# A change to a kernel

A Trainium2 kernel in raw Bass. Each change is traced through the code before it is run; then its result is given, and at the end why.

## The inputs

From the reference program:

~~~python
kernel_name = 'mk_gps_d1_gnn_r8_4ab911'
~~~

The reference program's inputs, by name, type and shape:

~~~text
x: float32 [1250, 1024]
src: int32 [20000]
dst: int32 [20000]
L0_gnn_W: float32 [1024, 1024]
L0_gnn_a: float32 [1, 2048]
L0_mix_proj_mat: float32 [64, 128]
L0_mix_wq: float32 [1024, 1024]
L0_mix_bq: float32 [1024]
L0_mix_wk: float32 [1024, 1024]
L0_mix_bk: float32 [1024]
L0_mix_wv: float32 [1024, 1024]
L0_mix_bv: float32 [1024]
L0_mix_wo: float32 [1024, 1024]
L0_mix_bo: float32 [1024]
L0_mix_ln1_g: float32 [1024]
L0_mix_ln1_b: float32 [1024]
L0_mix_w1: float32 [1024, 512]
L0_mix_b1: float32 [512]
L0_mix_w2: float32 [512, 1024]
L0_mix_b2: float32 [1024]
L0_mix_ln2_g: float32 [1024]
L0_mix_ln2_b: float32 [1024]
L0_ffn_w_gate: float32 [512, 1024]
L0_ffn_w_up: float32 [512, 1024]
L0_ffn_w_down: float32 [1024, 512]
~~~

## The kernel

This version passes the check below. Parts that the changes do not touch are left out, as marked.

~~~python
from contextlib import ExitStack
import concourse.bass as bass
from concourse import mybir
ALU = mybir.AluOpType
ACT = mybir.ActivationFunctionType
AX = mybir.AxisListType
F32 = mybir.dt.float32
F32R = mybir.dt.float32r
BF16 = mybir.dt.bfloat16
FP16 = mybir.dt.float16
I32 = mybir.dt.int32
U16 = mybir.dt.uint16
N, D = 1250, 1024
# ... lines 14 to 23 left out
HEADS, DH, KMAP = 16, 64, 128
# ... lines 25 to 29 left out
MAGIC = 12582912.0
# ... lines 31 to 37 left out
class Core:
# ... lines 39 to 51 left out
    def wait_x(self, engine, i, slot):
        engine.wait_ge(self.x_loaded[slot], self.x_base + MOVED + MOVED // 2 * (i - slot))
# ... lines 54 to 67 left out
    def wo_lo(self, dve, k):
        hi, lo = self.wo_parts(k)
        dve.wait_ge(self.wo_hi_ready, k + 1)
        dve.tensor_tensor(lo, self.raw[:, k % RAW, :], f32(hi), ALU.subtract).then_inc(self.wo_lo_ready, 1)
# ... lines 72 to 74 left out
    def attention_lo(self, dve, i):
        dve.wait_ge(self.at_hi_ready, i + 1)
        dve.tensor_tensor(self.at_lo[i % 2][:], self.at_in[:, i % 2], f32(self.at_hi[i % 2][:]), ALU.subtract).then_inc(self.at_lo_ready, 1)
    def passed(self, engine):
        engine.sem_inc(self.waits_passed, 1)
# ... lines 80 to 90 left out
def count_and_second_norm(core):
    nc, inp = core.nc, core.inp
    x2_hi, x2_lo = core.x2_hi, core.x2_lo
    with ExitStack() as ctx:
# ... lines 95 to 156 left out
        def groups_of(engine, t, registers):
            engine.reg_load(list(registers), span_i[0:1, :, t:t + 1].rearrange("p a t -> p (a t)"))
            return (engine.snap(registers[0], min_val=0, max_val=CHUNKS - 1), engine.snap(registers[1], min_val=1, max_val=CHUNKS))
# ... lines 160 to 178 left out
        def _(pool):
# ... lines 180 to 196 left out
            def inverse_root(at, mean_sq, rstd):
                pool.tensor_tensor(rstd[:], mean_sq[:], minus_half[:], ALU.pow).then_inc(s_rstd, 1)
                pool.wait_ge(s_rstd, at + 1)
                for n in range(2):
# ... lines 201 to 204 left out
                    pool.tensor_scalar(core.tmp[:], core.root[:], -0.5, 1.5, ALU.mult, ALU.add).then_inc(s_rstd, 1)
# ... lines 206 to 209 left out
            pool.tensor_scalar(core.var[:], core.var[:], 1.0 / D, 0.0, ALU.mult, ALU.add).then_inc(s_rstd, 1)
            pool.wait_ge(s_rstd, 1)
            pool.tensor_scalar(mean_sq[:], core.var[:], LN_EPS, 0.0, ALU.add, ALU.add).then_inc(s_rstd, 1)
# ... lines 213 to 219 left out
            pool.tensor_scalar(var2[:], var2[:], LN_EPS, 0.0, ALU.add, ALU.add).then_inc(s_rstd, 1)
# ... lines 221 to 225 left out
        def _(act):
            def first_stats(i):
                col = slice(i, i + 1)
# ... lines 229 to 236 left out
            def keep_counts(t):
# ... lines 238 to 240 left out
                for n, (a, w) in enumerate(THIRDS):
                    last = act.activation(kept(t)[:, a:a + w], p_cnt[0:T, t % 2, n, 0:w], ACT.Copy)
                last.then_inc(s_kept, 1)
            def normalise(i):
                col = slice(i, i + 1)
# ... lines 246 to 279 left out
        def _(dve):
# ... lines 281 to 307 left out
            chain(dve.tensor_scalar(span[:, 0:1], span[:, 0:1], float(CHUNKS), float(CHUNKS - 1), ALU.add, ALU.min))
            chain(dve.tensor_scalar(hit[:, 2], tab[:, 2], float(CHUNKS + 1), None, ALU.add))
            chain(dve.tensor_tensor(hit[:, 1], hit[:, 0], hit[:, 2], ALU.mult))
            chain(dve.tensor_reduce(span[:, 2:3], hit[:, 1], AX.X, ALU.max))
            chain(dve.tensor_scalar(span[:, 3:4], span[:, 0:1], 1.0, None, ALU.add))
# ... lines 313 to 317 left out
            def keep_lo(i):
                dve.wait_ge(s_hi, i + 1)
                cols = slice(i * T, (i + 1) * T)
                dve.tensor_tensor(x2_lo[:, :, cols], x2[:, i % 2], f32(x2_hi[:, :, cols]), ALU.subtract).then_inc(s_lo, 1)
            with dve.register("chunks_done") as done, dve.register("first_chunk") as r0, dve.register("past_chunk") as r1:
# ... lines 323 to 346 left out
                dve.tensor_tensor(core.mix_lo[VALUE][:], core.mix_in[VALUE][:], f32(core.mix_hi[VALUE][:]),
                                  ALU.subtract).then_inc(core.mix_lo_ready[VALUE], 1)
        @block.tensor
        def _(pe):
# ... lines 351 to 381 left out
            with pe.register("chunks_done") as done, pe.register("first_chunk") as r0, pe.register("past_chunk") as r1:
                pe.reg_mov(done, 0)
                def count_tile(t):
                    if t >= 2:
                        pe.wait_ge(s_kept, t - 1)
                    for n, (a, w) in enumerate(THIRDS):
                        pe.matmul(p_cnt[0:T, t % 2, n, 0:w], zeros[:], zero_rows[:, 0:w], start=True, stop=False)
                    first, past = groups_of(pe, t, (r0, r1))
                    with pe.Fori(first, past, HOT):
                        before = pe.snap(done, min_val=0, max_val=NT * (CHUNKS + HOT))
                        for j in range(HOT):
                            pe.wait_ge(s_hot, before + j + 1)
                            for n, (a, w) in enumerate(THIRDS):
# ... lines 395 to 397 left out
                    for n, (a, w) in enumerate(THIRDS):
# ... lines 399 to 407 left out
def node_features(core):
# ... lines 409 to 413 left out
    with ExitStack() as ctx:
# ... lines 415 to 454 left out
        def piece(n):
            which, part = divmod(n, 4)
            weight = inp[("L0_ffn_w_gate", "L0_ffn_w_up", "L0_ffn_w_down")[which]]
            rows = D * 128 // weight.shape[1]
            return weight[part * rows:(part + 1) * rows, :].rearrange("(a p) n -> p a n", p=128)
# ... lines 460 to 469 left out
        def _(pool):
            def load_piece(n):
                pool.dma_start(in_slot(n), piece(n % PIECES)).then_inc(s_f[n % 2], 16)
            def store_piece(n):
                pool.wait_ge(s_wk, n + 1)
                which, part = divmod(n, 4)
                pool.dma_start(core.ternary_dram[which][:, part * D:(part + 1) * D], turned[:, n % 2, :]).then_inc(s_tst[n % 2], 16)
# ... lines 477 to 496 left out
        def _(act):
            def normalise(i):
                core.wait_x(act, i, i % 2)
                col = slice(i, i + 1)
# ... lines 501 to 536 left out
        def _(dve):
            def keep_xt_lo(i):
                dve.wait_ge(s_thi, i + 1)
                dve.tensor_tensor(xt_lo[i % 2].rearrange("p (a k) t -> p a (k t)", a=2), p_tr[:, :, 0:4 * T],
                                  f32(xt_hi[i % 2]).rearrange("p (a k) t -> p a (k t)", a=2),
                                  ALU.subtract).then_inc(s_tlo, 1)
            def keep_h(i):
                dve.wait_ge(s_hhi, i + 1)
                dve.tensor_tensor(h_lo[:, i:i + 1, 0:D].rearrange("p a (b n) -> p (a b) n", b=2), p_h[0:T, i % 2],
                                  f32(h_hi[:, i:i + 1, 0:D]).rearrange("p a (b n) -> p (a b) n", b=2), ALU.subtract)
                for n, dot in enumerate((core.al, core.ar)):
# ... lines 548 to 554 left out
            def ternary_piece(n):
# ... lines 556 to 564 left out
                dve.tensor_tensor(ternary[:, n % 3, :], ternary[:, n % 3, :], below[:], ALU.subtract).then_inc(s_tern, 1)
            keep_xt_lo(0)
            dve.wait_ge(s_a, MOVED)
            for i in range(1, NT + 1):
                if i < NT:
                    keep_xt_lo(i)
                if i == 5:
                    dve.wait_ge(s_tot, 1)
                    dve.tensor_reduce(w_scale[:], p_tot[:, 0:PIECES].rearrange("p (w q) -> p w q", w=3), AX.X, ALU.add).then_inc(s_sc, 1)
# ... lines 574 to 582 left out
        def _(pe):
# ... lines 584 to 591 left out
            def products(i):
# ... lines 593 to 596 left out
                for n in range(2):
                    if n < len(turns):
                        turn(turns[n])
                    cols = slice(n * 512, (n + 1) * 512)
                    for k in range(K8):
                        for m, (left, right) in enumerate(((xt_lo, w_hi), (xt_hi, w_lo), (xt_hi, w_hi))):
                            last = pe.matmul(p_h[0:T, i % 2, n, :], left[i % 2][:, k, :], right[:, k, cols],
# ... lines 604 to 625 left out
def attend_over_edges(core):
# ... lines 627 to 629 left out
    with ExitStack() as ctx:
# ... lines 631 to 695 left out
        def _(pool):
            def weights_lo(i):
                pool.wait_ge(s_ahi, parts_of(i))
                pool.tensor_tensor(a_lo[:, i % 2], z[:, i % 2], f32(a_hi[:, i % 2]), ALU.subtract).then_inc(s_alo, 1)
            def add_b2(i):
                core.wait_x(pool, i, i % 2)
                pool.tensor_tensor(x_in[:, i % 2, :], x_in[:, i % 2, :], b2[:], ALU.add).then_inc(s_xb, 1)
            def add_x(i):
# ... lines 704 to 707 left out
                pool.tensor_tensor(gnn[:, i % 2, :], high[:].rearrange("p a n -> p (a n)")[:, 0:D], x_in[:, i % 2, :],
                                   ALU.add).then_inc(s_gnn, 1)
# ... lines 710 to 759 left out
        def _(dve):
            def scores(n):
# ... lines 762 to 767 left out
                dve.tensor_tensor(here, al_all[:, i * T:(i + 1) * T].rearrange("p (a s) -> p a s", a=1).to_broadcast([T, w, T]),
                                  core.ar[:, first:past].rearrange("p (d a) -> p d a", a=1).to_broadcast([T, w, T]),
                                  ALU.add).then_inc(s_z, 1)
# ... lines 771 to 778 left out
            def first_weights_lo(n):
                i, first, past = PARTS[n]
                dve.wait_ge(s_ahi, n + 1)
                dve.tensor_tensor(a_lo[:, i, first:past], z[:, i, first:past], f32(a_hi[:, i, first:past]),
                                  ALU.subtract).then_inc(s_alo, 1)
            def elu_parts(i):
                dve.wait_ge(s_o, i + 1)
                dve.wait_ge(s_hp, i)
                dve.tensor_scalar(rsum[:, 0:1], p_o[0:T, i % 2, 2, D - 2 * H_COLS:D - 2 * H_COLS + 1], GNN_EPS, None,
                                  ALU.add).then_inc(s_rs, 1)
# ... lines 789 to 792 left out
            def elu_sum(i):
                dve.wait_ge(s_em, i + 1)
                dve.wait_ge(s_hp, i + 1)
                dve.scalar_tensor_tensor(high[:], low[:], -1.0, high[:], ALU.add, ALU.add).then_inc(s_elu, 1)
# ... lines 797 to 813 left out
        def _(pe):
# ... lines 815 to 821 left out
            def products(part):
                i, first, past = PARTS[part]
                pe.wait_ge(s_alo, part + 1)
# ... lines 825 to 827 left out
                for n in range(3):
                    cols = slice(n * H_COLS, (n + 1) * H_COLS)
                    for d in range(first, past):
                        for m, (left, right) in enumerate(((a_lo, h_hi), (a_hi, h_lo), (a_hi, h_hi))):
                            last = pe.matmul(p_o[0:T, i % 2, n, 0:H_COLS], left[:, i % 2, d, :], right[:, d, cols],
# ... lines 833 to 835 left out
            for part in range(len(PARTS)):
                if part == 2:
                    pe.wait_ge(s_alk, 2)
                products(part)
VALUE, KEY, QUERY = 0, 1, 2
MIX_WEIGHTS = ["L0_mix_wv", "L0_mix_wk", "L0_mix_wq"]
COLUMNS = ["L0_mix_ln1_g", "L0_mix_ln1_b", "L0_mix_bk", "L0_mix_bv", "L0_mix_bq", "L0_mix_ln2_g", "L0_mix_ln2_b",
           "L0_mix_b1"]
COLUMN_AT = {name: slice(n * K8, n * K8 + (FF // 128 if name == "L0_mix_b1" else K8)) for n, name in enumerate(COLUMNS)}
COLUMN_COUNT = COLUMN_AT["L0_mix_b1"].stop
STEPS = 5
CHUNK = 2 * T
V_GROUPS = [(0, 3), (3, 3), (6, 4)]
def linear_attention(core):
    nc, inp = core.nc, core.inp
    x2_hi, x2_lo = core.x2_hi, core.x2_lo
    with ExitStack() as ctx:
        def sb(name, shape, dt=F32):
            return ctx.enter_context(nc.sbuf_tensor(name, shape, dt))
        def ps(name, shape):
            return ctx.enter_context(nc.psum_tensor(name, shape, F32))
        w_in, w_hi, w_lo = core.mix_in, core.mix_hi, core.mix_lo
        gnn_w_in, gnn_w_hi, gnn_w_lo = w_in, core.w_hi, core.w_lo
        bias = [core.cols[:, COLUMN_AT[f"L0_mix_b{n}"]] for n in "vkq"]
        proj = sb("proj", [128, 2, KMAP])
        proj_hi = sb("proj_hi", [128, 2, KMAP], F32R)
        proj_lo = sb("proj_lo", [128, 2, KMAP], F32R)
        half_pi = sb("half_pi", [128, 1])
        k_hi = sb("k_hi", [128, N], F32R)
        k_lo = sb("k_lo", [128, N], F32R)
        q_hi = sb("q_hi", [128, N], F32R)
        q_lo = sb("q_lo", [128, N], F32R)
        v_t = sb("v_t", [128, N])
        v_hi = sb("v_hi", [T, NT, 128], F32R)
        v_lo = sb("v_lo", [T, NT, 128], F32R)
        whole = sb("whole_turns", [128, 2, 512])
        part = sb("part_turn", [128, 2, 512])
        away = whole
        cs = sb("cos_sin", [128, 2, 1024])
        cs_hi = sb("cos_sin_hi", [128, 2, 1024], F32R)
        cs_lo = sb("cos_sin_lo", [128, 2, 1024], F32R)
        kv_t = sb("kv_t", [128, 4, 128])
        kv_hi = sb("kv_hi", [128, 4, 128], F32R)
        kv_lo = sb("kv_lo", [128, 4, 128], F32R)
        attn_t = core.attn_t
        p_w = ps("p_w", [128, 3, 512])
        p_p = ps("p_p", [128, 2, 512])
        p_kv = ps("p_kv", [128, 512])
        p_at = ps("p_at", [128, 512])
        p_tr = ps("p_tr5", [128, 4, 128])
        s_w, s_whi, s_wlo = core.mix_loaded, core.mix_hi_ready, core.mix_lo_ready
        s_zero = core.sem("zeros_written5")
        s_proj = core.sem("projection_loaded")
        s_prep = core.sem("projection_step")
        s_prod = core.sem("third_product_done")
        s_kqhi = core.sem("key_or_query_hi_kept")
        s_klo = core.sem("keys_kept")
        s_qlo = core.sem("queries_kept")
        s_vt = core.sem("values_kept")
        s_tr = core.sem("transposes_done5")
        s_trhi = core.sem("transposed_hi_kept")
        s_trlo = core.sem("transposed_kept")
        s_p = core.sem("phases_in_psum")
        s_whole = core.sem("whole_turns_ready")
        s_part = core.sem("part_turns_ready")
        s_away = core.sem("part_turns_abs_ready")
        s_cs = core.sem("cos_sin_ready")
        s_cshi = core.sem("cos_sin_hi_ready")
        s_cslo = [core.sem(f"cos_sin_lo_ready{i}") for i in range(2)]
        s_added = core.sem("step_added_to_kv")
        s_kvt = core.sem("kv_copied")
        s_at = core.sem("attention_in_psum")
        s_atk = core.sem("attention_kept")
        s_st = core.attention_stored
        s_gw = [core.sem(f"gnn_w_loaded{i}") for i in range(3)]
        s_gwhi = core.sem("gnn_w_hi_ready")
        s_gwlo = core.sem("gnn_w_lo_ready")
        block = ctx.enter_context(nc.Block())
        def done(j, k):
            return 2 * STEPS * j + k + 1
        def slot_free(engine, sem, j, k):
            if isinstance(j, int) and j == 0 and k < 2:
                return
            engine.wait_ge(sem, 2 * STEPS * j + k - 1)
        def lo_done(j, k):
            return STEPS * j + k // 2 + 1
        def keys_view(buf, slot):
            return buf[0:T, slot].rearrange("p (i h c m) -> p i h c m", i=2, h=2, c=2)
        def step_view(buf, k, c):
            if k < STEPS:
                return buf[0:T, k % 2].rearrange("p (i c m) -> p i c m", i=4, c=2)[:, :, c, :]
            return buf[:, k % 2, 0:4 * CHUNK].rearrange("p (h c t) -> p h c t", h=2, c=2)[:, :, c, :]
        def flat(buf, k):
            return buf[0:T, k % 2, 0:512] if k < STEPS else buf[:, k % 2, 0:2 * CHUNK]
        def rows(buf, k):
            if k < STEPS:
                return flat(buf, k).rearrange("p (i m) -> p i m", i=4)
            return flat(buf, k).rearrange("p (h t) -> p h t", h=2)
        def full(buf, k):
            return buf[0:T, k % 2, :] if k < STEPS else buf[:, k % 2, 0:4 * CHUNK]
        @block.sync
        def _(sp):
            sp.wait_ge(s_zero, 1)
            for h in range(2):
                sp.dma_start(proj[h * DH:(h + 1) * DH, h, :], inp["L0_mix_proj_mat"]).then_inc(s_proj, 16)
            for p in range(2):
                sp.wait_ge(core.counts_stored[p], MOVED * NT // 2)
                core.load_x(sp, p, p)
            def store(j):
                sp.wait_ge(s_atk, STEPS * j + STEPS)
                sp.dma_start(core.attn_dram[bass.ds(j * 128, 128), :], attn_t[:]).then_inc(s_st, 16)
            with sp.Fori(0, PAIRS - 1) as j:
                for which in (KEY, VALUE, QUERY):
                    sp.wait_ge(s_wlo[which], j + 1)
                    core.load_mix(sp, which, j + 1)
                store(j)
            for k in range(K8):
                if k < 3:
                    sp.wait_ge(s_wlo[k], PAIRS)
                else:
                    sp.wait_ge(s_gwlo, k - 2)
                sp.dma_start(gnn_w_in[k % 3][:].rearrange("p k n -> p (k n)"), inp["L0_gnn_W"][k * 128:(k + 1) * 128, :]
                             ).then_inc(s_gw[k % 3], 16)
            store(PAIRS - 1)
        @block.gpsimd
        def _(pool):
            pool.memset(proj[:], 0.0).then_inc(s_zero, 1)
            pool.memset(half_pi[:], HALF_PI).then_inc(s_zero, 1)
            pool.memset(f32(kv_hi[:]), 0.0).then_inc(s_zero, 1)
            pool.memset(f32(kv_lo[:]), 0.0).then_inc(s_zero, 1)
            def split_lo(which, j):
                pool.wait_ge(s_whi[which], j + 1)
                pool.tensor_tensor(w_lo[which][:], w_in[which][:], f32(w_hi[which][:]), ALU.subtract).then_inc(s_wlo[which], 1)
            def keep_lo(j, k):
                pool.wait_ge(s_cshi, done(j, k))
                pool.tensor_tensor(full(cs_lo, k), full(cs, k), f32(full(cs_hi, k)), ALU.subtract).then_inc(s_cslo[0], 1)
            pool.wait_ge(s_proj, 32)
            pool.tensor_scalar(proj[:], proj[:], 1.0 / (DH ** 0.5 * 2 * 3.141592653589793), None, ALU.mult).then_inc(s_prep, 1)
            pool.wait_ge(s_prep, 1)
            pool.tensor_copy(proj_hi[:], proj[:]).then_inc(s_prep, 1)
            pool.wait_ge(s_prep, 2)
            pool.tensor_tensor(proj_lo[:], proj[:], f32(proj_hi[:]), ALU.subtract).then_inc(s_prep, 1)
            def pair(j, more):
                keep_lo(j, 0)
                if more:
                    split_lo(KEY, j + 1)
                keep_lo(j, 2)
                if more:
                    split_lo(VALUE, j + 1)
                keep_lo(j, 4)
                if more:
                    split_lo(QUERY, j + 1)
                keep_lo(j, 6)
                keep_lo(j, 8)
            with pool.Fori(0, PAIRS - 1) as j:
                pair(j, True)
            pair(PAIRS - 1, False)
        @block.scalar
        def _(act):
            def split_hi(which, j):
                act.wait_ge(s_w[which], 16 * j + 16)
                act.activation(w_hi[which][:], w_in[which][:], ACT.Copy).then_inc(s_whi[which], 1)
            def keep_run(which, j, n):
                a, w = THIRDS[n]
                act.wait_ge(s_prod, 9 * j + 3 * which + n + 1)
                core.passed(act)
                out = (v_t, k_hi, q_hi)[which]
# ... lines 1003 to 1008 left out
            def keep_kv(j):
                act.wait_ge(s_tr, 4 * j + 4)
                for h in range(2):
                    last = act.activation(kv_hi[:, 2 * h:2 * h + 2, h * DH:(h + 1) * DH],
                                          p_tr[:, 2 * h:2 * h + 2, h * DH:(h + 1) * DH], ACT.Copy, scale=1.0 / KMAP)
                last.then_inc(s_trhi, 1)
            def cos_sin(j, k):
                act.wait_ge(s_part, done(j, k))
                if not (isinstance(j, int) and j == 0 and k < 2):
                    act.wait_ge(s_cslo[k % 2], lo_done(j, k) - 1)
                act.activation(step_view(cs, k, 1), rows(part, k), ACT.Sin, scale=TWO_PI)
                act.wait_ge(s_away, done(j, k))
                act.activation(step_view(cs, k, 0), rows(away, k), ACT.Sin, scale=TWO_PI,
                               bias=half_pi[0:T if k < STEPS else 128, :]).then_inc(s_cs, 1)
                act.wait_ge(s_cs, done(j, k))
                if k < 2:
                    if not (isinstance(j, int) and j == 0):
                        act.wait_ge(s_at, STEPS * j + k - 1)
                elif k < STEPS + 2:
                    act.wait_ge(s_added, STEPS * j + k - 1)
                else:
                    act.wait_ge(s_at, STEPS * j + k - 1 - STEPS)
# ... lines 1031 to 1036 left out
            def keep_attention(j, c):
                act.wait_ge(s_at, STEPS * j + c + 1)
                act.activation(attn_t[:, c * CHUNK:(c + 1) * CHUNK], p_at[:, 0:CHUNK], ACT.Copy).then_inc(s_atk, 1)
# ... lines 1040 to 1048 left out
            def pair(j, more):
                keep_run(QUERY, j, 0)
                if more:
                    split_hi(KEY, j + 1)
                cos_sin(j, 2)
                keep_run(QUERY, j, 1)
                if more:
                    split_hi(VALUE, j + 1)
                cos_sin(j, 3)
                keep_run(QUERY, j, 2)
                cos_sin(j, 4)
                if more:
                    keep_run(VALUE, j + 1, 0)
                    split_hi(QUERY, j + 1)
                cos_sin(j, 5)
                if more:
                    keep_run(VALUE, j + 1, 1)
                cos_sin(j, 6)
                if not more:
                    gnn_w_high(0)
                keep_kv(j)
                if more:
                    keep_run(VALUE, j + 1, 2)
                act.wait_ge(s_st, 16 * j)
                keep_attention(j, 0)
                cos_sin(j, 7)
                if more:
                    keep_run(KEY, j + 1, 0)
                    keep_v(j + 1, 0)
                else:
                    gnn_w_high(1)
                    gnn_w_high(2)
                keep_attention(j, 1)
                cos_sin(j, 8)
                if more:
                    keep_run(KEY, j + 1, 1)
                    keep_v(j + 1, 1)
                else:
                    gnn_w_high(3)
                    gnn_w_high(4)
                keep_attention(j, 2)
                cos_sin(j, 9)
                if more:
                    keep_v(j + 1, 2)
                else:
                    gnn_w_high(5)
                keep_attention(j, 3)
                if more:
                    cos_sin(j + 1, 0)
                    keep_run(KEY, j + 1, 2)
                else:
                    gnn_w_high(6)
                keep_attention(j, 4)
                if more:
                    cos_sin(j + 1, 1)
                else:
                    gnn_w_high(7)
            with act.Fori(0, PAIRS - 1) as j:
                pair(j, True)
            pair(PAIRS - 1, False)
        @block.vector
        def _(dve):
            def keep_run(which, j, n):
                a, w = THIRDS[n]
                dve.wait_ge(s_kqhi, 6 * j + (3 if which == QUERY else 0) + n + 1)
                hi, lo, s = (k_hi, k_lo, s_klo) if which == KEY else (q_hi, q_lo, s_qlo)
                dve.scalar_tensor_tensor(lo[:, a:a + w], p_w[:, n, 0:w], bias[which][:, bass.ds(j, 1)], f32(hi[:, a:a + w]),
                                         ALU.add, ALU.subtract).then_inc(s, 1)
            def keep_v(j, group):
                first, count = V_GROUPS[group]
                dve.wait_ge(s_trhi, 4 * j + group + 1)
                dve.tensor_tensor(v_lo[:, first:first + count, :], p_tr[0:T, 0:count, :],
                                  f32(v_hi[:, first:first + count, :]), ALU.subtract).then_inc(s_trlo, 1)
            def keep_kv(j):
                dve.wait_ge(s_trhi, 4 * j + 4)
                for h in range(2):
                    block_h = (slice(None), slice(2 * h, 2 * h + 2), slice(h * DH, (h + 1) * DH))
                    last = dve.scalar_tensor_tensor(kv_lo[block_h], p_tr[block_h], 1.0 / KMAP, f32(kv_hi[block_h]),
                                                    ALU.mult, ALU.subtract)
                last.then_inc(s_trlo, 1)
            def phases(j, k):
                dve.wait_ge(s_p, done(j, k))
                slot_free(dve, s_cs, j, k)
                dve.tensor_scalar(flat(whole, k), flat(p_p, k), MAGIC, -MAGIC, ALU.add, ALU.add).then_inc(s_whole, 1)
                dve.wait_ge(s_whole, done(j, k))
                dve.tensor_tensor(flat(part, k), flat(p_p, k), flat(whole, k), ALU.subtract).then_inc(s_part, 1)
                dve.wait_ge(s_part, done(j, k))
                dve.scalar_tensor_tensor(flat(away, k), flat(part, k), -1.0, flat(part, k), ALU.mult, ALU.min).then_inc(s_away, 1)
            def keep_lo(j, k):
                dve.wait_ge(s_cshi, done(j, k))
                dve.tensor_tensor(full(cs_lo, k), full(cs, k), f32(full(cs_hi, k)), ALU.subtract).then_inc(s_cslo[1], 1)
            def gnn_w_low(k):
                dve.wait_ge(s_gwhi, k + 1)
                dve.tensor_tensor(gnn_w_lo[:, k, :], gnn_w_in[k % 3][:].rearrange("p k n -> p (k n)"), f32(gnn_w_hi[:, k, :]),
                                  ALU.subtract).then_inc(s_gwlo, 1)
            def copy_kv(j):
                dve.wait_ge(s_added, STEPS * (j + 1))
                dve.tensor_copy(kv_t[:], p_kv[:].rearrange("p (b m) -> p b m", b=4)).then_inc(s_kvt, 1)
            for which in (KEY, QUERY):
                dve.wait_ge(s_whi[which], 1)
                dve.tensor_tensor(w_lo[which][:], w_in[which][:], f32(w_hi[which][:]), ALU.subtract).then_inc(s_wlo[which], 1)
            for n in range(3):
                keep_run(KEY, 0, n)
            dve.wait_ge(s_zero, 4)
            for group in range(3):
                keep_v(0, group)
            phases(0, 0)
            phases(0, 1)
            def pair(j, more):
                keep_run(QUERY, j, 0)
                keep_lo(j, 1)
                phases(j, 2)
                keep_run(QUERY, j, 1)
                phases(j, 3)
                keep_run(QUERY, j, 2)
                keep_lo(j, 3)
                phases(j, 4)
                phases(j, 5)
                phases(j, 6)
                copy_kv(j)
                keep_lo(j, 5)
                keep_kv(j)
                phases(j, 7)
                if more:
                    keep_run(KEY, j + 1, 0)
                    keep_v(j + 1, 0)
                else:
                    gnn_w_low(0)
                keep_lo(j, 7)
                phases(j, 8)
                if more:
                    keep_run(KEY, j + 1, 1)
                    keep_v(j + 1, 1)
                else:
                    gnn_w_low(1)
                    gnn_w_low(2)
                phases(j, 9)
                if more:
                    keep_v(j + 1, 2)
                else:
                    gnn_w_low(3)
                    gnn_w_low(4)
                keep_lo(j, 9)
                if more:
                    phases(j + 1, 0)
                    keep_run(KEY, j + 1, 2)
                    phases(j + 1, 1)
                else:
                    for k in range(5, K8):
                        gnn_w_low(k)
            with dve.Fori(0, PAIRS - 1) as j:
                pair(j, True)
            pair(PAIRS - 1, False)
        @block.tensor
        def _(pe):
            def product(which, j, n, first=0, past=K8):
                a, w = THIRDS[n]
                if first == 0:
                    pe.wait_ge(s_wlo[which], j + 1)
                for k in range(first, past):
                    for m, (left, right) in enumerate(((w_lo, x2_hi), (w_hi, x2_lo), (w_hi, x2_hi))):
                        last = pe.matmul(p_w[:, n, 0:w], left[which][:, k, :], right[:, k, a:a + w],
                                         start=(k == 0 and m == 0), stop=(k == K8 - 1 and m == 2))
                if past == K8:
                    last.then_inc(s_prod, 1)
            def value_run(j, n, first=0, past=K8):
                if first == 0:
                    pe.wait_ge(s_qlo, 3 * j - 2 + n)
                product(VALUE, j, n, first, past)
            def key_run(j, n, first=0, past=K8):
                if first == 0:
                    pe.wait_ge(s_vt, 3 * j + n + 1)
                product(KEY, j, n, first, past)
            def query_run(j, n):
                pe.wait_ge(s_klo, 3 * j + n + 1)
                product(QUERY, j, n)
            def transpose_v(j, group):
                first, count = V_GROUPS[group]
                pe.wait_ge(s_vt, 3 * j + group + 1)
                pe.wait_ge(s_trlo, 4 * j + group)
                for i in range(count):
                    tile = slice((first + i) * T, (first + i + 1) * T)
                    last = pe.transpose(p_tr[0:T, i, :], v_t[:, tile], core.ident[:])
                last.then_inc(s_tr, 1)
            def transpose_kv(j):
                pe.wait_ge(s_kvt, j + 1)
                pe.wait_ge(s_trlo, 4 * j + 3)
                for b in range(4):
                    last = pe.transpose(p_tr[:, b, :], kv_t[:, b, :], core.ident[:])
                last.then_inc(s_tr, 1)
            def key_phases(j, k):
                pe.wait_ge(s_klo, 3 * j + (2 * T * (k + 1) - 1) // 417 + 1)
                slot_free(pe, s_part, j, k)
                for i in range(2):
                    tile = slice((2 * k + i) * T, (2 * k + i + 1) * T)
                    for m, (left, right) in enumerate(((k_lo, proj_hi), (k_hi, proj_lo), (k_hi, proj_hi))):
                        last = pe.matmul(p_p[0:T, k % 2, i * 256:(i + 1) * 256], left[:, tile], right[:].rearrange("p h m -> p (h m)"),
                                         start=(m == 0), stop=(m == 2))
                last.then_inc(s_p, 1)
            def query_phases(j, k):
                c = k - STEPS
                pe.wait_ge(s_qlo, 3 * j + (CHUNK * (c + 1) - 1) // 417 + 1)
# ... lines 1251 to 1258 stand in the diff
                    pe.wait_ge(s_kvt, j)
                pe.wait_ge(s_trlo, 4 * j + (1, 2, 2, 3, 3)[k])
                pe.wait_ge(s_cslo[k % 2], lo_done(j, k))
                hi, lo = keys_view(cs_hi, k % 2), keys_view(cs_lo, k % 2)
                for i in range(2):
                    for m, (left, right) in enumerate(((v_lo, hi), (v_hi, lo), (v_hi, hi))):
                        last = pe.matmul(p_kv[:], left[:, 2 * k + i, :], right[:, i].rearrange("p h c m -> p (h c m)"),
                                         start=(k == 0 and i == 0 and m == 0), stop=(k == STEPS - 1 and i == 1 and m == 2))
                last.then_inc(s_added, 1)
            def attend(j, k):
                c = k - STEPS
                pe.wait_ge(s_trlo, 4 * j + 4)
                pe.wait_ge(s_cslo[k % 2], lo_done(j, k))
                pe.wait_ge(s_atk, STEPS * j + c)
                for b in range(4):
                    cols = slice(b * CHUNK, (b + 1) * CHUNK)
                    for m, (left, right) in enumerate(((kv_lo, cs_hi), (kv_hi, cs_lo), (kv_hi, cs_hi))):
                        last = pe.matmul(p_at[:, 0:CHUNK], left[:, b, :], right[:, k % 2, cols],
                                         start=(b == 0 and m == 0), stop=(b == 3 and m == 2))
                last.then_inc(s_at, 1)
            for n in range(3):
                product(VALUE, 0, n)
            for n in range(3):
                key_run(0, n)
            for group in range(3):
                transpose_v(0, group)
            pe.wait_ge(s_prep, 3)
            key_phases(0, 0)
            key_phases(0, 1)
            def pair(j, more):
                half = K8 // 2
                for k in range(3):
                    query_run(j, k)
                    accumulate_kv(j, k)
                    if k + 2 < STEPS:
                        key_phases(j, k + 2)
                for k in range(3, STEPS):
                    if more:
                        value_run(j + 1, k - 3)
                    accumulate_kv(j, k)
                    query_phases(j, k + 2)
                if more:
                    value_run(j + 1, 2, 0, half)
                transpose_kv(j)
                if more:
                    value_run(j + 1, 2, half, K8)
                attend(j, 5)
                query_phases(j, 7)
                if more:
                    key_run(j + 1, 0)
                    transpose_v(j + 1, 0)
                attend(j, 6)
                query_phases(j, 8)
                if more:
                    key_run(j + 1, 1)
                    transpose_v(j + 1, 1)
                attend(j, 7)
                query_phases(j, 9)
                if more:
                    key_run(j + 1, 2, 0, half)
                    transpose_v(j + 1, 2)
                attend(j, 8)
                if more:
                    key_phases(j + 1, 0)
                    key_run(j + 1, 2, half, K8)
                attend(j, 9)
                if more:
                    key_phases(j + 1, 1)
            with pe.Fori(0, PAIRS - 1) as j:
                pair(j, True)
            pair(PAIRS - 1, False)
def project_attention(core):
    nc, inp, x1 = core.nc, core.inp, core.rows
    W1_PARTS = K8 // 2
    F4 = FF // 128
    g2, b2c = core.cols[:, COLUMN_AT["L0_mix_ln2_g"]], core.cols[:, COLUMN_AT["L0_mix_ln2_b"]]
    b1c = core.cols[:, COLUMN_AT["L0_mix_b1"]]
    with ExitStack() as ctx:
        def sb(name, shape, dt=F32):
            return ctx.enter_context(nc.sbuf_tensor(name, shape, dt))
        raw, at_in = core.raw, core.at_in
        w_rest = sb("wo_rest", [128, 2, K8 - 1, D], F32R)
        core.wo_parts = lambda k: (core.wo_first[:, 0], core.wo_first[:, 1]) if k == 0 else (w_rest[:, 0, k - 1], w_rest[:, 1, k - 1])
# ... lines 1342 to 1402 left out
        def _(act):
# ... lines 1404 to 1415 left out
            def stats(i):
                col = slice(i, i + 1)
# ... lines 1418 to 1444 left out
        def _(pool):
            def add_bias(i):
                pool.wait_ge(s_xn, i + 1)
                pool.tensor_tensor(xn[:, i % 2], xn[:, i % 2], bo[:], ALU.add).then_inc(s_xb, 1)
            pool.wait_ge(s_elu, 1)
            pool.tensor_tensor(gnn, high.rearrange("p a n -> p (a n)")[:, 0:D], x_in[:, LAST % 2, :], ALU.add).then_inc(s_gnn, 1)
# ... lines 1451 to 1461 left out
        def _(dve):
            def add(i):
# ... lines 1464 to 1469 left out
                dve.scalar_tensor_tensor(x1[:, i, :].rearrange("p (b n) -> p b n", b=2), p_o[i % 2][0:T], 1.0,
                                         xn[:, i % 2].rearrange("p (b n) -> p b n", b=2), ALU.mult, ALU.add,
# ... lines 1472 to 1477 left out
            dve.tensor_scalar(rsum[:, 0:1], p_last[0:T, 2, D - 2 * H_COLS:D - 2 * H_COLS + 1], GNN_EPS, None, ALU.add).then_inc(s_rs, 1)
# ... lines 1479 to 1484 left out
            dve.scalar_tensor_tensor(high, low, -1.0, high, ALU.add, ALU.add).then_inc(s_elu, 1)
            add(0)
            for k in range(K8):
                dve.wait_ge(s_whi, k + 1)
                dve.scalar_tensor_tensor(core.w1_lo[:, k, :], w1_raw(k), g2[:, k:k + 1], f32(core.w1_hi[:, k, :]), ALU.mult,
                                         ALU.subtract).then_inc(s_wlo, 1)
            dve.wait_ge(s_c, 1)
            dve.tensor_tensor(core.c1[:], p_c, b1c, ALU.add).then_inc(s_ck, 1)
            for i in range(2, NT):
                core.attention_lo(dve, i)
                add(i - 1)
            add(NT - 1)
        @block.tensor
        def _(pe):
            def products(i, first=False):
# ... lines 1500 to 1502 left out
                for k in range(K8):
# ... lines 1504 to 1506 left out
                    for m, (left, right) in enumerate(((at_lo, hi), (at_hi, lo), (at_hi, hi))):
                        for n in range(2):
                            last = pe.matmul(p_o[i % 2][0:T, n, :], left[i % 2][:, k, :], right[:, n * 512:(n + 1) * 512],
# ... lines 1510 to 1530 left out
def row_rstd(core, pool, s_step, at, i, small):
    col = slice(i, i + 1)
    var, rough, square = small[:, 0:1], small[:, 1:2], small[:, 2:3]
    pool.wait_ge(s_step, at)
    pool.tensor_scalar(var, core.var[:, col], 1.0 / D, LN_EPS, ALU.mult, ALU.add).then_inc(s_step, 1)
# ... lines 1536 to 1540 left out
    pool.tensor_scalar(square, square, -0.5, 1.5, ALU.mult, ALU.add).then_inc(s_step, 1)
# ... lines 1542 to 1545 left out
def feed_forward_and_quantised(core):
# ... lines 1547 to 1550 left out
    with ExitStack() as ctx:
# ... lines 1552 to 1629 left out
        def _(sp):
# ... lines 1631 to 1641 left out
            for n, w in enumerate((w_gate, w_up, w_down)):
# ... lines 1643 to 1662 left out
        def _(act):
# ... lines 1664 to 1686 left out
            def squares(i, s_stat, at):
                col = slice(i, i + 1)
# ... lines 1689 to 1705 left out
            def round_x(i):
# ... lines 1707 to 1709 left out
                act.activation(xq[:, i % 2], z8[0:T, i % 2], ACT.Copy, bias=-MAGIC).then_inc(s_xq, 1)
# ... lines 1711 to 1719 left out
            def round_hidden(i):
# ... lines 1721 to 1723 left out
                act.activation(hq[:, i % 2], hid8[:], ACT.Copy, bias=-MAGIC).then_inc(s_hq, 1)
# ... lines 1725 to 1799 left out
        def _(dve):
            def split_lo(n):
                dve.wait_ge(s_whi, n + 1)
                dve.tensor_tensor(w2_lo[:, n, :], w_in[:, n % 2, :], f32(w2_hi[:, n, :]), ALU.subtract).then_inc(s_wlo, 1)
            def keep_zt(i):
                dve.wait_ge(s_thi, i + 1)
                cols = slice((i % 2) * T, (i % 2 + 1) * T)
                dve.tensor_tensor(zt_lo[:, :, cols].rearrange("p (a k) t -> p a k t", a=2),
                                  (first_z[i] if i < 2 else p_t)[:, :, 0:4 * T].rearrange("p a (k t) -> p a k t", k=4),
                                  f32(zt_hi[:, :, cols]).rearrange("p (a k) t -> p a k t", a=2), ALU.subtract).then_inc(s_tlo, 1)
            def hidden_halves(c, f):
# ... lines 1811 to 1814 left out
                dve.tensor_tensor(hid_lo[:, f], hid[:, f], f32(hid_hi[:, f]), ALU.subtract).then_inc(s_hlo, 1)
            def residual(i):
# ... lines 1817 to 1819 left out
                dve.tensor_tensor(rows[:, i, :], rows[:, i, :], gnn_in[:, i % 2], ALU.add).then_inc(s_xg, 1)
            def add(i):
# ... lines 1822 to 1824 left out
                dve.scalar_tensor_tensor(row, p_a[i % 2][0:T], 1.0, row, ALU.mult, ALU.add,
# ... lines 1826 to 1835 left out
            def scale_x(i):
# ... lines 1837 to 1840 left out
                dve.tensor_scalar(values, values, most[:, 2:3], MAGIC, ALU.mult, ALU.add).then_inc(s_lift, 1)
            def hidden8(i):
# ... lines 1843 to 1848 left out
                dve.tensor_scalar(hid8[:], hid8[:], most2[:, 2:3], MAGIC, ALU.mult, ALU.add).then_inc(s_lift2, 1)
            def result(i):
                dve.wait_ge(s_d, i + 1)
                row = rows[:, i, :].rearrange("p (b n) -> p b n", b=2)
                dve.scalar_tensor_tensor(row, p_a[i % 2][0:T], factor[:, i, 2:3], row, ALU.mult, ALU.add).then_inc(s_out, 1)
# ... lines 1854 to 1856 left out
            for c in range(CH):
# ... lines 1858 to 1880 left out
                add(2 * c)
# ... lines 1882 to 1884 left out
                add(2 * c + 1)
# ... lines 1886 to 1901 left out
        def _(pe):
# ... lines 1903 to 1911 left out
            def hidden(c, f):
# ... lines 1913 to 1918 left out
                for k in range(K8):
                    for m, (left, right) in enumerate(((w1_lo, zt_hi), (w1_hi, zt_lo), (w1_hi, zt_hi))):
                        last = pe.matmul(p_1[:, f % 2, 0:2 * T], left[:, k, f * 128:(f + 1) * 128], right[:, k, :],
                                         start=(k == 0 and m == 0), stop=(k == K8 - 1 and m == 2))
                last.then_inc(s_1, 1)
            def outer(i, n):
# ... lines 1925 to 1931 left out
                tile = slice((i % 2) * T, (i % 2 + 1) * T)
                for f in range(F4):
                    for m, (left, right) in enumerate(((hid_lo, w2_hi), (hid_hi, w2_lo), (hid_hi, w2_hi))):
                        last = pe.matmul(p_a[i % 2][0:T, n, :], left[:, f, tile], right[:, f, n * 512:(n + 1) * 512],
# ... lines 1936 to 1946 left out
            def gate_up(i):
# ... lines 1948 to 1954 left out
                for n, w in enumerate((w_gate, w_up)):
# ... lines 1956 to 2019 left out
def gps_layer_kernel(nc, inputs, out):
    with ExitStack() as stack:
        core = Core(nc, stack, inputs, out)
        core.ident = core.keep("ident", [128, 128], F32)
        core.ident_ready = core.sem("ident_ready")
        core.mean = core.keep("row_sums", [T, NT], F32)
        core.negmean = core.keep("neg_means", [T, NT], F32)
        core.var = core.keep("variances", [T, NT], F32)
        core.root = core.keep("roots", [T, NT], F32)
        core.tmp = core.keep("first_rstd", [T, NT], F32)
        core.rstd = core.keep("rstd", [T, NT], F32)
        core.rstd2 = core.keep("rstd2", [T, NT], F32)
        core.ln_scale = core.keep("ln_scale", [T, NT], F32)
        core.ln_shift = core.keep("ln_shift", [T, NT], F32)
        core.xn_shift = core.keep("xn_shift", [T, NT], F32)
        core.gnn_dram = nc.dram_tensor("gnn_dram", (NT, T, D), F32).ap()
        core.counts_dram = nc.dram_tensor("counts_dram", (NT, T, NT, T), U16).ap()
        core.attn_dram = nc.dram_tensor("attn_dram", (D, N), F32).ap()
        core.ternary_dram = [nc.dram_tensor(f"ternary_dram{n}", (128, FF * D // 128), BF16).ap() for n in range(3)]
        core.ident_b = core.keep("ident_b", [128, 128], BF16)
        core.minus_half = core.keep("minus_half", [T, NT], F32)
        core.c1 = core.keep("hidden_bias", [128, FF // 128], F32)
        core.w_mean = core.keep("w_mean", [128, 3], F32)
        core.al = core.keep("al", [T, NT], F32)
        core.ar = core.keep("ar", [T, NT], F32)
        core.vectors = core.keep("vectors", [COLUMN_COUNT, 128], F32)
        core.vectors_loaded = core.sem("vectors_loaded")
        core.cols = core.keep("columns", [128, COLUMN_COUNT], F32)
        core.counts_stored = [nc.alloc_semaphore(name=f"counts_stored{i}") for i in range(2)]
        core.gnn_stored = [nc.alloc_semaphore(name=f"gnn_stored{i}") for i in range(2)]
        core.attention_stored = nc.alloc_semaphore(name="attention_stored")
        core.attention_loaded = [nc.alloc_semaphore(name=f"attention_loaded{i}") for i in range(2)]
        core.raw_loaded = [nc.alloc_semaphore(name=f"raw_loaded{i}") for i in range(RAW)]
        core.wo_hi_ready, core.wo_lo_ready, core.at_hi_ready, core.at_lo_ready, core.last_attended, core.first_transposed = (
            nc.alloc_semaphore(name=name) for name in ("wo_hi_ready", "wo_lo_ready", "at_hi_ready", "at_lo_ready",
                                                       "last_tile_attended", "first_z7_transposed"))
        core.mix_loaded, core.mix_hi_ready, core.mix_lo_ready = (
            [nc.alloc_semaphore(name=f"{what}_{n}") for n in "vkq"] for what in ("weights_loaded", "weights_hi", "weights_lo"))
        with ExitStack() as gnn:
            core.attn_t = gnn.enter_context(nc.sbuf_tensor("attn_t", [128, N], F32, side="right"))
            with nc.sbuf_tensor("x2", [128, 2 * K8 * N], F32R) as x2:
# ... lines 2061 to 2063 left out
                with ExitStack() as pairs:
                    core.mix_in, core.mix_hi, core.mix_lo = (
                        [pairs.enter_context(nc.sbuf_tensor(f"mix_{part}_{n}", [128, K8, 128], dt)) for n in "vkq"]
                        for part, dt in (("in", F32), ("hi", F32R), ("lo", F32R)))
# ... lines 2068 to 2070 left out
                core.h_hi = gnn.enter_context(nc.sbuf_tensor("h_hi", [T, NT, H_EXT], F32R, side="right"))
                core.h_lo = gnn.enter_context(nc.sbuf_tensor("h_lo", [T, NT, H_EXT], F32R, side="right"))
# ... lines 2073 to 2085 left out
        core.rows = core.stack.enter_context(nc.sbuf_tensor("rows", [T, NT, D], F32, side="right"))
        core.w1_hi = stack.enter_context(nc.sbuf_tensor("w1_hi", [128, K8, FF], F32R, side="right"))
        core.w1_lo = stack.enter_context(nc.sbuf_tensor("w1_lo", [128, K8, FF], F32R, side="right"))
# ... lines 2089 to 2111 left out
~~~

## The check

Each version is built for the chip and then run in the instruction-level simulator with its race detector on. The run must end, and the outputs must be finite and agree with the reference within bounds. A version can fail by a data race, a semaphore race, a deadlock, NaN or inf, wrong values, a read of memory that it has not written, or a refusal by the build. The simulator fills memory that was never written with NaN and refuses most reads of bytes that still belong to an earlier tile. The race detector takes semaphore waits and drains, with what follows from them, as order. Queue order serves between TensorE's matmuls and transposes, except in the row-tile case below; on another engine it does not order a compute instruction's write after an earlier compute instruction's read, whatever the distance. It also counts as data races, when nothing orders them, two engines on one PSUM bank and 32-partition quadrant, reads included; two matmuls from different row tiles of one tiling mode into one bank and quadrant; and two Pool instructions in which different Q7 cores both read or both write the same 16 partitions, the cores being counted from each operand's start partition. A wait on an engine's compute instruction covers its earlier compute instructions. Most reads of SBUF or PSUM bytes last written under another tensor's name are refused, padding included.

## Change 1, to the kernel above

~~~diff
--- before.py
+++ after.py
@@ -1251,8 +1251,9 @@
                 slot_free(pe, s_part, j, k)
                 for h in range(2):
                     for m, (left, right) in enumerate(((proj_lo, q_hi), (proj_hi, q_lo), (proj_hi, q_hi))):
-                        last = pe.matmul(p_p[:, k % 2, h * CHUNK:(h + 1) * CHUNK], left[:, h, :], right[:, c * CHUNK:(c + 1) * CHUNK],
-                                         start=(m == 0), stop=(m == 2))
+                        hd = slice(h * DH, (h + 1) * DH)
+                        last = pe.matmul(p_p[:, k % 2, h * CHUNK:(h + 1) * CHUNK], left[hd, h, :], right[hd, c * CHUNK:(c + 1) * CHUNK],
+                                         start=(m == 0), stop=(m == 2), tile_position=(h * DH, 0))
                 last.then_inc(s_p, 1)
             def accumulate_kv(j, k):
                 if k == 0:
~~~

### Trace

1. The diff has one hunk, inside `query_phases`. It adds `hd = slice(h * DH, (h + 1) * DH)`. The stationary operand becomes `left[hd, h, :]` and the moving one `right[hd, c * CHUNK:(c + 1) * CHUNK]`, where both had all 128 partitions. It also adds `tile_position=(h * DH, 0)`. The output `p_p[:, k % 2, h * CHUNK:(h + 1) * CHUNK]`, the start and stop flags, the waits and `s_p` are unchanged.

2. Sizes: `V_GROUPS` covers 3 + 3 + 4 = 10 tiles and N = 1250, so T = 125 and CHUNK = 250. DH = 64 and KMAP = 128. For h = 0, `hd` is 0:64; for h = 1 it is 64:128. Operand shapes are then [64, 128] stationary and [64, 250] moving, with output [128, 250]. Contraction lengths agree and the output has 128 partitions, matching M = 128. Start partitions 0 and 64 match tile rows 0 and 64, and output partition 0 matches tile column 0, which is the match asked for by the Trainium skill's "TensorE: Matmul & The Clock Gate". The placement looks legal. For float32r in a 64-row tile the skill does not state a prohibition, so a build refusal stays a small residual.

3. Does halving the contraction lose a term? `pool.memset(proj[:], 0.0)` zeroes everything, then `sp.dma_start(proj[h * DH:(h + 1) * DH, h, :], ...)` fills only rows of half h. So plane h = 0 is zero on rows 64:128 and plane h = 1 is zero on rows 0:64. `proj_hi` is a copy and `proj_lo` a difference, so both keep those zeros. The dropped products were all zero, and the sums are mathematically the same.

4. Were the narrowed reads written in time? `pe.wait_ge(s_prep, 3)` stands before the first phases and covers both proj halves. `pe.wait_ge(s_qlo, 3 * j + (CHUNK * (c + 1) - 1) // 417 + 1)` covers the query columns: c = 0 gives 249 // 417 + 1 = 1, c = 2 gives 749 // 417 + 1 = 2, c = 4 gives 1249 // 417 + 1 = 3. The new reads are subsets of the old ones, so these waits still cover them.

5. Which banks do the two halves write? `p_p` is `[128, 2, 512]` in fp32, so each `k % 2` plane is 2 KiB, one bank. First trip k = 5: bank 1, h = 0 writes columns 0:250 and h = 1 writes 250:500. Middle k = 7 is bank 1 again; k = 8 uses bank 0; last k = 9 uses bank 1. In every trip both halves share one bank, on all four partition quadrants.

6. What orders h = 0 against h = 1? In the loop are six matmuls: three from row tile (0, 0), then three from row tile (64, 0). The only increment is `last.then_inc(s_p, 1)` after both, and no wait stands between the halves. Before the change each used all 128 rows, one row tile, and queue order sufficed. Now both are 64-row by 128-column tiles of one mode, at different rows. Per the skill's "PSUM — Partial Sum Buffer", different row tiles may not access one bank at the same time, and software must keep them apart. Disjoint columns do not help, because the collision is per bank and quadrant. The check names this pair as a data race and excludes row tiles from what TensorE queue order covers. The fault is reached in `pair(0, ...)` at `query_phases(j, k + 2)` with k = 3, thus phase 5.

7. Accumulation bits: each half opens with `start=(m == 0)`, clearing the bank's bits. The h = 0 group has already issued its m = 2 before h = 1 starts, so no later accumulation of it is disturbed in issue order. This adds no wrong value of its own.

8. Other accesses to the bank: `slot_free(pe, s_part, j, k)` waits for 10 * j + k - 1, which for k = 5 is 4 at j = 0, i.e. the part turns of phase 3, the last reader of bank 1, are done. That reuse is closed. Semaphore counts are untouched, since `s_p` still rises once per phase, so no deadlock arises.

9. Weighing: values, shapes, waits and counts hold. The unordered writes from row tiles 0 and 64 into one `p_p` bank and the same quadrants occur in every query phase, on every schedule. A refusal of the tiled float32r operand at build is possible but unsupported by any line. The forecast is a data race, first at phase 5 of pair 0.

Verdict before the run: it fails with a data race (chance of passing: 4 in 100).

### Result

The version failed with a data race.

~~~text
PsumBankConflict: PSUM bank conflict (core 0): PE WRITE(p_p) and the earlier PE WRITE(p_p) both use PSUM bank 4, partitions 0-31, and nothing orders them: the earlier instruction is PE instruction #998 and engine PE is only synchronized with PE instructions through #953. PSUM collision: two Tensor Engine matmuls from different row tiles (stationary operands at SBUF partitions 0 and 64, tiling mode 64x128) write the same PSUM bank quadrant (partitions 0-127 and 0-127) without ordering. The PE array runs different row tiles of one tiling mode concurrently; on trn2 this is NRT error 1004 (PSUM_COLLISION) at 4 or more fp32 columns per matmul and silently wrong sums at 1-2 columns.
Prior Instruction I-2965 :  PE Matmult out=[dt.float32@p_p_set+512:[[1024, 128], [1, 250]]] in=[dt.float32r@q_hi_set:[[1250, 64], [1, 250]], dt.float32r@proj_hi_set:[[256, 64], [1, 128]]] start_tensor_calc=False stop_tensor_calc=True tile_size=(64, 128) tile_position=(0, 0) 
Current Instruction I-2966 :  PE Matmult out=[dt.float32@p_p_set+762:[[1024, 128], [1, 250]]] in=[dt.float32r@q_hi_set+80000:[[1250, 64], [1, 250]], dt.float32r@proj_lo_set+16512:[[256, 64], [1, 128]]] start_tensor_calc=True stop_tensor_calc=False tile_size=(64, 128) tile_position=(64, 0) 
~~~

## Trying a fix

Step 6 found this: I-2965 at `p_p_set+512`, tile (64, 128) at (0, 0), is h = 0's last matmul; I-2966 at +762, tile (64, 0), opens h = 1. PSUM is full with eight banks; the repair supplies a completion wait between the halves.

~~~diff
--- before.py
+++ after.py
@@ -897,4 +897,5 @@
         s_trlo = core.sem("transposed_kept")
         s_p = core.sem("phases_in_psum")
+        s_half = core.sem("query_first_half_done")
         s_whole = core.sem("whole_turns_ready")
         s_part = core.sem("part_turns_ready")
@@ -1255,4 +1256,7 @@
                         last = pe.matmul(p_p[:, k % 2, h * CHUNK:(h + 1) * CHUNK], left[hd, h, :], right[hd, c * CHUNK:(c + 1) * CHUNK],
                                          start=(m == 0), stop=(m == 2), tile_position=(h * DH, 0))
+                    if h == 0:
+                        last.then_inc(s_half, 1)
+                        pe.wait_ge(s_half, STEPS * j + c + 1)
                 last.then_inc(s_p, 1)
             def accumulate_kv(j, k):
~~~

The wait on h = 0's last matmul covers its earlier ones, so row tile 64 starts after row tile 0 has finished. `s_half` rises five times per pair, and phase c waits for 5 * j + c + 1, already issued, so no deadlock. Reuse of a bank by a later phase stays ordered through `s_part`. The remaining risks are the one extra semaphore and a later fault that the stop hid; both look small. Chance of passing: 90 in 100.

The patched version passed the check.

The run confirms that a wait on the last h = 0 matmul orders the two row tiles, that `s_half` counts without a deadlock, and that no second fault was hidden; the patched version was not run on a chip. The patch cures the fault and keeps the 64-row operands and `tile_position`. It gives up the overlap of the two row tiles within a query phase. No other printed matmul needs mending.

## Why change 1 failed

Queue order does not separate matmuls from different row tiles of one tiling mode in one PSUM bank and quadrant, and disjoint columns do not help; the message and the Trainium skill's "PSUM — Partial Sum Buffer" give the rule. Before the change all six matmuls used all 128 rows, hence one row tile, and queue order was enough.

A chip would be harmed too: that page measured error 1004 at 4 or more fp32 columns, and here there are 250. This kernel was not run on a chip.

The trace in hindsight. The forecast was right. Steps 5 and 6 decided it, and both hold. Recounted, k = 5 waits for 10 * 0 + 5 - 1 = 4 on `s_part`, and the query waits give 1, 2 and 3 for c = 0, 2 and 4, as written. The result settles the doubt in steps 2 and 9 about the build: float32r operands in 64-row tiles were built, and the patched version passes with them. The message's moving operand at column 0 and its output in plane 1 agree with phase 5; the pair number is not named. The run of the patched version showed no second fault. The definition of T is left out; step 2 inferred T = 125, and the message's 250 columns bear out CHUNK = 250. The deciding steps need nothing else from left-out lines.

To carry over. When a matmul's contraction is narrowed to row tiles at different start partitions, check that outputs of different row tiles of one tiling mode do not share a PSUM bank and 32-partition quadrant, or have a wait between them, since disjoint columns and queue order do not separate them. If the outputs move to other banks, recount the waits that free those banks.
